# A change to a kernel

A Trainium2 kernel in Tile. Each change is traced through the code before it is run; then its result is given, and at the end why.

## The kernel

This version passes the check below.

~~~python
from contextlib import ExitStack
import concourse.bass as bass
import concourse.tile as tile
from concourse import mybir
from concourse.bass import ts
from concourse.masks import make_identity
from concourse._compat import with_exitstack
FP = mybir.dt.float32
AF = mybir.ActivationFunctionType
ALU = mybir.AluOpType
AX = mybir.AxisListType
P = 128
TB = 512
NT = TB // P
EPS = 1e-5
@with_exitstack
def kernel_body(
    ctx: ExitStack,
    tc: tile.TileContext,
    x: bass.AP,
    decay: bass.AP,
    wqT: bass.AP,
    wvT: bass.AP,
    wgT: bass.AP,
    woT: bass.AP,
    ln_g: bass.AP,
    ln_b: bass.AP,
    gate_w: bass.AP,
    w1: bass.AP,
    b1: bass.AP,
    w2: bass.AP,
    b2: bass.AP,
    out: bass.AP,
):
    nc = tc.nc
    B, L, D = x.shape
    H = decay.shape[0]
    E, _, F = w1.shape
    NC = D // P
    NF = F // P
    NB = B * L // TB
    BPS = L // TB
    DH = D // H
    xb = x.rearrange("b (n t p) d -> (b n) p t d", t=NT, p=P)
    ob = out.rearrange("b (n t p) d -> (b n) p t d", t=NT, p=P)
    const = ctx.enter_context(tc.tile_pool(name="const", bufs=1))
    work = ctx.enter_context(tc.tile_pool(name="work", bufs=2))
    small = ctx.enter_context(tc.tile_pool(name="small", bufs=2))
    ps_a = ctx.enter_context(tc.tile_pool(name="ps_a", bufs=3, space=bass.MemoryType.PSUM))
    ps_h = ctx.enter_context(tc.tile_pool(name="ps_h", bufs=3, space=bass.MemoryType.PSUM))
    ps_o = ctx.enter_context(tc.tile_pool(name="ps_o", bufs=2, space=bass.MemoryType.PSUM))
    x_tiles = {}
    def load_x(i):
        t = work.tile([P, NT, D], FP, tag="x", name=f"x_{i}", bufs=3)
        nc.sync.dma_start(out=t, in_=xb[i])
        x_tiles[i] = t
    load_x(0)
    def load_square(name, w):
        t = const.tile([P, NC, D], FP, tag=name, name=name)
        nc.sync.dma_start(out=t, in_=w.rearrange("(c p) o -> p c o", p=P))
        return t
    lam_row = const.tile([1, H], FP, tag="lam_row", name="lam_row")
    nc.scalar.dma_start(out=lam_row, in_=decay[:, 1, :].rearrange("h x -> x h"))
    wv_sb = load_square("wv_sb", wvT)
    wq_sb = load_square("wq_sb", wqT)
    wg_sb = load_square("wg_sb", wgT)
    wo_sb = load_square("wo_sb", woT)
    lng_sb = const.tile([P, NC], FP, tag="lng", name="lng_sb")
    nc.scalar.dma_start(out=lng_sb, in_=ln_g)
    lnb_sb = const.tile([P, NC], FP, tag="lnb", name="lnb_sb")
    nc.scalar.dma_start(out=lnb_sb, in_=ln_b)
    gw_sb = const.tile([P, NC, E], FP, tag="gw", name="gw_sb")
    nc.scalar.dma_start(out=gw_sb, in_=gate_w.rearrange("(c p) e -> p c e", p=P))
    b1_sb = const.tile([P, E * NF], FP, tag="b1", name="b1_sb")
    nc.scalar.dma_start(out=b1_sb, in_=b1)
    b2_sb = const.tile([E, D], FP, tag="b2", name="b2_sb")
    nc.scalar.dma_start(out=b2_sb, in_=b2)
    w1_sb, w2_sb = [], []
    for e in range(E):
        t = const.tile([P, NC, F], FP, tag=f"w1_{e}", name=f"w1_{e}")
        nc.scalar.dma_start(out=t, in_=w1[e].rearrange("(c p) f -> p c f", p=P))
        w1_sb.append(t)
        t = const.tile([P, NF, D], FP, tag=f"w2_{e}", name=f"w2_{e}")
        nc.scalar.dma_start(out=t, in_=w2[e].rearrange("(c p) d -> p c d", p=P))
        w2_sb.append(t)
    if NB > 1:
        load_x(1)
    ident = const.tile([P, P], FP, tag="ident", name="ident")
    make_identity(nc, ident)
    ones_d = const.tile([P, P], FP, tag="ones_d", name="ones_d")
    nc.vector.memset(ones_d, 1.0 / D)
    eps_sb = const.tile([P, 1], FP, tag="eps", name="eps_sb")
    nc.vector.memset(eps_sb, EPS)
    rank_sb = const.tile([P, NT, E], FP, tag="rank", name="rank_sb")
    for e in range(E):
        nc.vector.memset(rank_sb[:, :, e : e + 1], float(E - e))
    lam_ch = const.tile([1, H, DH], FP, tag="lam_ch", name="lam_ch")
    nc.vector.tensor_copy(lam_ch, lam_row.unsqueeze(2).broadcast_to([1, H, DH]))
    lam_flat = lam_ch.rearrange("x h d -> x (h d)")
    lam_ps = ps_a.tile([P, TB], FP, tag="pa", name="lam_ps")
    for c in range(NC):
        nc.tensor.transpose(lam_ps[:, c : c + 1], lam_flat[:, ts(c, P)], ident[:1, :1])
    lam_col = const.tile([P, NC], FP, tag="lam_col", name="lam_col")
    nc.vector.tensor_copy(lam_col, lam_ps[:, :NC])
    ones_t = const.tile([P, TB], FP, tag="ones_t", name="ones_t")
    nc.vector.memset(ones_t, 1.0)
    lam_sb = const.tile([P, NC, TB], FP, tag="lam", name="lam_sb")
    for c in range(NC):
        nc.vector.tensor_scalar_mul(lam_sb[:, c, :], ones_t, lam_col[:, c : c + 1])
    def rstd_of(var, name):
        n = var.shape[1]
        std = small.tile([P, n, 1], FP, tag="std", name=f"std_{name}")
        nc.scalar.activation(std, var, AF.Sqrt, bias=eps_sb)
        r = small.tile([P, n, 1], FP, tag="rstd", name=f"rstd_{name}")
        nc.vector.reciprocal(r, std)
        return r
    def layernorm_rows(src, dst, name):
        mv = small.tile([P, NT, 2], FP, tag="mv", name=f"mv_{name}")
        for t in range(NT):
            st = small.tile([P, 6], FP, tag="bnst", name=f"bnst_{name}_{t}", bufs=4)
            nc.vector.bn_stats(st, src[:, t, :])
            nc.vector.bn_aggr(mv[:, t, :], st)
        r = rstd_of(mv[:, :, 1:2], name)
        for t in range(NT):
            nc.vector.tensor_scalar(
                dst[:, t, :], src[:, t, :], mv[:, t, 0:1], r[:, t, :], ALU.subtract, ALU.mult
            )
    def columns_of(src, dst, name):
        for c in range(NC):
            pt = ps_a.tile([P, TB], FP, tag="pa", name=f"pt_{name}_{c}")
            for t in range(NT):
                nc.tensor.transpose(pt[:, ts(t, P)], src[:, t, ts(c, P)], ident)
            if c % 2 == 0:
                nc.vector.tensor_copy(dst[:, c, :], pt)
            else:
                nc.scalar.copy(dst[:, c, :], pt)
    def project(w, xT, o, name):
        ps = ps_a.tile([P, TB], FP, tag="pa", name=name)
        for c in range(NC):
            nc.tensor.matmul(
                ps, w[:, c, ts(o, P)], xT[:, c, :], start=(c == 0), stop=(c == NC - 1)
            )
        return ps
    def mean_over_channels(src, name):
        ps = ps_a.tile([P, TB], FP, tag="pa", name=name)
        for c in range(NC):
            nc.tensor.matmul(ps, ones_d, src[:, c, :], start=(c == 0), stop=(c == NC - 1))
        return ps
    states = {}
    routed = {}
    def attention(i):
        x_t = x_tiles.pop(i)
        xT = work.tile([P, NC, TB], FP, tag="xT", name=f"xT_{i}")
        columns_of(x_t, xT, f"x_{i}")
        yield
        state = work.tile([P, NC, TB], FP, tag="state", name=f"state_{i}")
        for o in range(NC):
            v_ps = project(wv_sb, xT, o, f"v_{i}_{o}")
            first = i % BPS == 0
            nc.vector.tensor_tensor_scan(
                state[:, o, :],
                lam_sb[:, o, :],
                v_ps,
                0.0 if first else states[i - 1][:, o, TB - 1 : TB],
                ALU.mult,
                ALU.add,
            )
        states[i] = state
        yield
        y = work.tile([P, NC, TB], FP, tag="y", name=f"y_{i}")
        for o in range(NC):
            q_ps = project(wq_sb, xT, o, f"q_{i}_{o}")
            nc.vector.tensor_tensor(y[:, o, :], q_ps, state[:, o, :], ALU.mult)
        yield
        gate = work.tile([P, NC, TB], FP, tag="gate", name=f"gate_{i}")
        for o in range(NC):
            g_ps = project(wg_sb, xT, o, f"g_{i}_{o}")
            nc.scalar.activation(gate[:, o, :], g_ps, AF.Sigmoid)
            nc.vector.tensor_tensor(gate[:, o, :], g_ps, gate[:, o, :], ALU.mult)
        yield
        mu_ps = mean_over_channels(y, f"mu_{i}")
        sq = work.tile([P, NC, TB], FP, tag="sq", name=f"sq_{i}", bufs=1)
        for c in range(NC):
            nc.vector.tensor_tensor(y[:, c, :], y[:, c, :], mu_ps, ALU.subtract)
            nc.gpsimd.tensor_tensor(sq[:, c, :], y[:, c, :], y[:, c, :], ALU.mult)
        yield
        var_ps = mean_over_channels(sq, f"var_{i}")
        rs = work.tile([P, TB], FP, tag="rs", name=f"rs_{i}", bufs=1)
        nc.scalar.activation(rs, var_ps, AF.Sqrt, bias=eps_sb)
        nc.vector.reciprocal(rs, rs)
        for c in range(NC):
            nc.vector.tensor_tensor(y[:, c, :], y[:, c, :], rs, ALU.mult)
            nc.vector.tensor_scalar(
                y[:, c, :], y[:, c, :], lng_sb[:, c : c + 1], lnb_sb[:, c : c + 1],
                ALU.mult, ALU.add,
            )
            nc.gpsimd.tensor_tensor(y[:, c, :], y[:, c, :], gate[:, c, :], ALU.mult)
        yield
        r = work.tile([P, NT, D], FP, tag="r", name=f"r_{i}", bufs=1)
        for t in range(NT):
            o_ps = ps_a.tile([P, TB], FP, tag="pa", name=f"ao_{i}_{t}")
            for c in range(NC):
                nc.tensor.matmul(
                    o_ps[:, :D], y[:, c, ts(t, P)], wo_sb[:, c, :],
                    start=(c == 0), stop=(c == NC - 1),
                )
            nc.vector.tensor_tensor(r[:, t, :], o_ps[:, :D], x_t[:, t, :], ALU.add)
        yield
        x1 = work.tile([P, NT, D], FP, tag="x1", name=f"x1_{i}")
        layernorm_rows(r, x1, f"a{i}")
        yield
        x1T = work.tile([P, NC, TB], FP, tag="x1T", name=f"x1T_{i}")
        columns_of(x1, x1T, f"x1_{i}")
        yield
        lg_ps = ps_a.tile([P, NT, E], FP, tag="pa", name=f"lg_{i}")
        for t in range(NT):
            for c in range(NC):
                nc.tensor.matmul(
                    lg_ps[:, t, :], x1T[:, c, ts(t, P)], gw_sb[:, c, :],
                    start=(c == 0), stop=(c == NC - 1),
                )
        def stat(name):
            return small.tile([P, NT, 1], FP, tag=name, name=f"{name}_{i}")
        def row(name):
            return small.tile([P, NT, E], FP, tag=name, name=f"{name}_{i}")
        def wide(s):
            return s.broadcast_to([P, NT, E])
        m = stat("m")
        nc.vector.tensor_reduce(m, lg_ps, AX.X, ALU.max)
        g = row("g")
        nc.vector.tensor_tensor(g, lg_ps, wide(m), ALU.subtract)
        nc.scalar.activation(g, g, AF.Exp)
        den = stat("den")
        nc.vector.tensor_reduce(den, g, AX.X, ALU.add)
        nc.vector.reciprocal(den, den)
        nc.vector.tensor_tensor(g, g, wide(den), ALU.mult)
        yield
        def largest(src, name):
            top = stat(f"top{name}")
            nc.vector.tensor_reduce(top, src, AX.X, ALU.max)
            eq = row(f"eq{name}")
            nc.vector.tensor_tensor(eq, src, wide(top), ALU.is_equal)
            nc.vector.tensor_tensor(eq, eq, rank_sb, ALU.mult)
            best = stat(f"best{name}")
            nc.vector.tensor_reduce(best, eq, AX.X, ALU.max)
            hot = row(f"hot{name}")
            nc.vector.tensor_tensor(hot, eq, wide(best), ALU.is_equal)
            return top, hot
        top1, hot1 = largest(g, "1")
        rest = row("rest")
        nc.vector.scalar_tensor_tensor(rest, hot1, -2.0, g, ALU.mult, ALU.add)
        top2, hot2 = largest(rest, "2")
        yield
        tot = stat("tot")
        nc.vector.tensor_tensor(tot, top1, top2, ALU.add)
        nc.vector.tensor_scalar_add(tot, tot, 1e-8)
        nc.vector.reciprocal(tot, tot)
        cw = row("cw")
        nc.vector.tensor_tensor(hot1, hot1, hot2, ALU.add)
        nc.vector.tensor_tensor(cw, g, hot1, ALU.mult)
        nc.vector.tensor_tensor(cw, cw, wide(tot), ALU.mult)
        ct_ps = ps_a.tile([E, TB], FP, tag="pa", name=f"ct_{i}")
        for t in range(NT):
            nc.tensor.transpose(ct_ps[:, ts(t, P)], cw[:, t, :], ident)
        cwT = small.tile([E, TB], FP, tag="cwT", name=f"cwT_{i}")
        nc.scalar.copy(cwT, ct_ps)
        yield
        acc = work.tile([P, NT, D], FP, tag="acc", name=f"acc_{i}")
        for t in range(NT):
            bb_ps = ps_a.tile([P, TB], FP, tag="pa", name=f"bb_{i}_{t}")
            nc.tensor.matmul(bb_ps[:, :D], cwT[:, ts(t, P)], b2_sb, start=True, stop=True)
            nc.vector.scalar_tensor_tensor(
                acc[:, t, :], x1[:, t, :], 2.0, bb_ps[:, :D], ALU.mult, ALU.add
            )
        routed[i] = (x1T, cw, acc)
    def expert_hidden(i, e, x1T):
        hT = work.tile([P, NF, TB], FP, tag="hT", name=f"hT_{i}_{e}")
        for f in range(NF):
            ph = ps_h.tile([P, TB], FP, tag="ph", name=f"ph_{i}_{e}_{f}")
            for c in range(NC):
                nc.tensor.matmul(
                    ph, w1_sb[e][:, c, ts(f, P)], x1T[:, c, :],
                    start=(c == 0), stop=(c == NC - 1),
                )
            k = e * NF + f
            nc.scalar.activation(hT[:, f, :], ph, AF.Relu, bias=b1_sb[:, k : k + 1])
        return hT
    def expert_out(i, e, hT, cw, acc):
        for t in range(NT):
            po = ps_o.tile([P, D], FP, tag="po", name=f"po_{i}_{e}_{t}")
            for f in range(NF):
                nc.tensor.matmul(
                    po, hT[:, f, ts(t, P)], w2_sb[e][:, f, :],
                    start=(f == 0), stop=(f == NF - 1),
                )
            nc.vector.scalar_tensor_tensor(
                acc[:, t, :], po, cw[:, t, e : e + 1], acc[:, t, :], ALU.mult, ALU.add
            )
        if e == E - 1:
            res = work.tile([P, NT, D], FP, tag="res", name=f"res_{i}")
            layernorm_rows(acc, res, f"f{i}")
            nc.sync.dma_start(out=ob[i], in_=res)
    for _ in attention(0):
        pass
    pending = None
    for i in range(NB):
        if i + 2 < NB:
            load_x(i + 2)
        ahead = attention(i + 1) if i + 1 < NB else iter(())
        x1T, cw, acc = routed.pop(i)
        for e in range(E):
            hT = expert_hidden(i, e, x1T)
            next(ahead, None)
            if pending is not None:
                expert_out(*pending)
            pending = (i, e, hT, cw, acc)
            next(ahead, None)
        for _ in ahead:
            pass
    expert_out(*pending)
def kernel(**inputs):
    import numpy as _np
    import concourse.bacc as _bacc
    import concourse.tile as _tile
    from concourse import mybir as _mybir
    from concourse.bass_utils import run_bass_kernel_spmd as _run
    a = {name[3:]: _np.asarray(v) for name, v in inputs.items()}
    def columns(v):
        return v.reshape(-1, P).T
    laid = {
        "x": a["attn_x"],
        "decay": a["attn_decay"],
        "wqT": a["attn_Wq"].T,
        "wvT": a["attn_Wv"].T,
        "wgT": a["attn_Wg"].T,
        "woT": a["attn_Wo"].T,
        "ln_g": columns(a["attn_ln_g"]),
        "ln_b": columns(a["attn_ln_b"]),
        "gate_w": a["ffn_gate_W"],
        "w1": a["ffn_W1"],
        "b1": columns(a["ffn_b1"]),
        "w2": a["ffn_W2"],
        "b2": a["ffn_b2"],
    }
    nc = _bacc.Bacc("TRN2", target_bir_lowering=False, num_devices=1)
    arrays, args = {}, []
    for name, v in laid.items():
        v = _np.ascontiguousarray(v)
        arrays[f"in_{name}_dram"] = v
        args.append(nc.dram_tensor(f"in_{name}_dram", v.shape, _mybir.dt.from_np(v.dtype), kind="ExternalInput").ap())
    args.append(nc.dram_tensor("out_0_dram", laid["x"].shape, _mybir.dt.float32, kind="ExternalOutput").ap())
    with _tile.TileContext(nc) as tc:
        kernel_body(tc, *args)
    r = _run(nc, [arrays], core_ids=[0])
    return r.results[0]["out_0_dram"]
~~~

## The check

Each version is built for the chip and then run in the instruction-level simulator with its race detector on. The run must end, and the outputs must be finite and agree with the reference within bounds. A version can fail by a data race, a semaphore race, a deadlock, NaN or inf, wrong values, a read of memory that it has not written, or a refusal by the build. The simulator fills memory that was never written with NaN and refuses most reads of bytes that still belong to an earlier tile. Tile gives a tile its slot at its first write; tiles of one tag take their slots in the order in which the code first writes them, while other ready work may be reordered; a deadlock over slots is found when the kernel is built.

## Change 1, to the kernel above

~~~diff
--- before.py
+++ after.py
@@ -2,17 +2,21 @@
 import concourse.bass as bass
 import concourse.tile as tile
 from concourse import mybir
-from concourse.bass import ts
+from concourse.bass import ds, ts
 from concourse.masks import make_identity
 from concourse._compat import with_exitstack
 FP = mybir.dt.float32
+I32 = mybir.dt.int32
 AF = mybir.ActivationFunctionType
 ALU = mybir.AluOpType
 AX = mybir.AxisListType
 P = 128
 TB = 512
 NT = TB // P
+SL = 256
+NS = SL // P
 EPS = 1e-5
+GROUPS = (12, 4)
 @with_exitstack
 def kernel_body(
     ctx: ExitStack,
@@ -41,11 +45,14 @@
     NB = B * L // TB
     BPS = L // TB
     DH = D // H
+    assert sum(GROUPS) == NB
     xb = x.rearrange("b (n t p) d -> (b n) p t d", t=NT, p=P)
     ob = out.rearrange("b (n t p) d -> (b n) p t d", t=NT, p=P)
     const = ctx.enter_context(tc.tile_pool(name="const", bufs=1))
     work = ctx.enter_context(tc.tile_pool(name="work", bufs=2))
     small = ctx.enter_context(tc.tile_pool(name="small", bufs=2))
+    slot = ctx.enter_context(tc.tile_pool(name="slot", bufs=2))
+    dram = ctx.enter_context(tc.tile_pool(name="dram", bufs=1, space=bass.MemoryType.DRAM))
     ps_a = ctx.enter_context(tc.tile_pool(name="ps_a", bufs=3, space=bass.MemoryType.PSUM))
     ps_h = ctx.enter_context(tc.tile_pool(name="ps_h", bufs=3, space=bass.MemoryType.PSUM))
     ps_o = ctx.enter_context(tc.tile_pool(name="ps_o", bufs=2, space=bass.MemoryType.PSUM))
@@ -54,46 +61,40 @@
         t = work.tile([P, NT, D], FP, tag="x", name=f"x_{i}", bufs=3)
         nc.sync.dma_start(out=t, in_=xb[i])
         x_tiles[i] = t
-    load_x(0)
     def load_square(name, w):
         t = const.tile([P, NC, D], FP, tag=name, name=name)
-        nc.sync.dma_start(out=t, in_=w.rearrange("(c p) o -> p c o", p=P))
+        nc.scalar.dma_start(out=t, in_=w.rearrange("(c p) o -> p c o", p=P))
         return t
+    load_x(0)
     lam_row = const.tile([1, H], FP, tag="lam_row", name="lam_row")
     nc.scalar.dma_start(out=lam_row, in_=decay[:, 1, :].rearrange("h x -> x h"))
     wv_sb = load_square("wv_sb", wvT)
     wq_sb = load_square("wq_sb", wqT)
     wg_sb = load_square("wg_sb", wgT)
-    wo_sb = load_square("wo_sb", woT)
     lng_sb = const.tile([P, NC], FP, tag="lng", name="lng_sb")
     nc.scalar.dma_start(out=lng_sb, in_=ln_g)
     lnb_sb = const.tile([P, NC], FP, tag="lnb", name="lnb_sb")
     nc.scalar.dma_start(out=lnb_sb, in_=ln_b)
+    load_x(1)
+    wo_sb = load_square("wo_sb", woT)
     gw_sb = const.tile([P, NC, E], FP, tag="gw", name="gw_sb")
     nc.scalar.dma_start(out=gw_sb, in_=gate_w.rearrange("(c p) e -> p c e", p=P))
-    b1_sb = const.tile([P, E * NF], FP, tag="b1", name="b1_sb")
-    nc.scalar.dma_start(out=b1_sb, in_=b1)
-    b2_sb = const.tile([E, D], FP, tag="b2", name="b2_sb")
-    nc.scalar.dma_start(out=b2_sb, in_=b2)
-    w1_sb, w2_sb = [], []
-    for e in range(E):
-        t = const.tile([P, NC, F], FP, tag=f"w1_{e}", name=f"w1_{e}")
-        nc.scalar.dma_start(out=t, in_=w1[e].rearrange("(c p) f -> p c f", p=P))
-        w1_sb.append(t)
-        t = const.tile([P, NF, D], FP, tag=f"w2_{e}", name=f"w2_{e}")
-        nc.scalar.dma_start(out=t, in_=w2[e].rearrange("(c p) d -> p c d", p=P))
-        w2_sb.append(t)
-    if NB > 1:
-        load_x(1)
     ident = const.tile([P, P], FP, tag="ident", name="ident")
     make_identity(nc, ident)
-    ones_d = const.tile([P, P], FP, tag="ones_d", name="ones_d")
-    nc.vector.memset(ones_d, 1.0 / D)
-    eps_sb = const.tile([P, 1], FP, tag="eps", name="eps_sb")
-    nc.vector.memset(eps_sb, EPS)
+    ones = const.tile([P, P], FP, tag="ones", name="ones")
+    nc.vector.memset(ones, 1.0)
+    tri = const.tile([P, P], FP, tag="tri", name="tri")
+    nc.gpsimd.affine_select(
+        out=tri, in_=ones, compare_op=ALU.is_gt, fill=0.0, base=0,
+        pattern=[[1, P]], channel_multiplier=-1,
+    )
+    half_neg = const.tile([P, NT, 1], FP, tag="half_neg", name="half_neg")
+    nc.vector.memset(half_neg, -0.5)
     rank_sb = const.tile([P, NT, E], FP, tag="rank", name="rank_sb")
     for e in range(E):
         nc.vector.memset(rank_sb[:, :, e : e + 1], float(E - e))
+    nc.vector.tensor_scalar_mul(lng_sb, lng_sb, 0.5)
+    nc.vector.tensor_scalar_mul(lnb_sb, lnb_sb, 0.5)
     lam_ch = const.tile([1, H, DH], FP, tag="lam_ch", name="lam_ch")
     nc.vector.tensor_copy(lam_ch, lam_row.unsqueeze(2).broadcast_to([1, H, DH]))
     lam_flat = lam_ch.rearrange("x h d -> x (h d)")
@@ -107,33 +108,55 @@
     lam_sb = const.tile([P, NC, TB], FP, tag="lam", name="lam_sb")
     for c in range(NC):
         nc.vector.tensor_scalar_mul(lam_sb[:, c, :], ones_t, lam_col[:, c : c + 1])
-    def rstd_of(var, name):
+    MAXS = 4 + 14
+    m_tab = const.tile([1, MAXS, E], FP, tag="m_tab", name="m_tab")
+    nc.gpsimd.iota(m_tab, [[1, MAXS], [0, E]], base=0, channel_multiplier=0,
+                   allow_small_or_imprecise_dtypes=True)
+    e_tab = const.tile([1, MAXS, E], FP, tag="e_tab", name="e_tab")
+    nc.gpsimd.iota(e_tab, [[0, MAXS], [1, E]], base=0, channel_multiplier=0,
+                   allow_small_or_imprecise_dtypes=True)
+    class Group:
+        def __init__(self, k, n_blocks):
+            self.k, self.n_blocks = k, n_blocks
+            self.cap = n_blocks * TB
+            self.dump = E * self.cap
+            rows = self.dump + SL
+            self.xs = dram.tile([rows, D], FP, tag=f"xs_{k}", name=f"xs_{k}")
+            self.ys = dram.tile([rows, D], FP, tag=f"ys_{k}", name=f"ys_{k}")
+            self.first = const.tile([P, E], FP, tag=f"first_{k}", name=f"first_{k}")
+            nc.gpsimd.iota(self.first, [[self.cap, E]], base=0, channel_multiplier=0,
+                           allow_small_or_imprecise_dtypes=True)
+            self.base = self.first
+            self.taken = const.tile([1, E], FP, tag=f"taken_{k}", name=f"taken_{k}")
+            nc.vector.memset(self.taken, 0.0)
+            self.off = const.tile([1, MAXS, E], FP, tag=f"off_{k}", name=f"off_{k}")
+            nc.vector.tensor_scalar(
+                self.off, m_tab, float(SL), float(-self.dump), ALU.mult, ALU.add
+            )
+    groups = [Group(k, n) for k, n in enumerate(GROUPS)]
+    place = {}
+    for gr in groups:
+        for j in range(gr.n_blocks):
+            place[len(place)] = (gr, j)
+    def rstd_of(var, name, eps=EPS):
         n = var.shape[1]
-        std = small.tile([P, n, 1], FP, tag="std", name=f"std_{name}")
-        nc.scalar.activation(std, var, AF.Sqrt, bias=eps_sb)
         r = small.tile([P, n, 1], FP, tag="rstd", name=f"rstd_{name}")
-        nc.vector.reciprocal(r, std)
+        nc.gpsimd.tensor_scalar(r, var, eps, 1.0, ALU.add, ALU.mult)
+        nc.gpsimd.tensor_tensor(r, r, half_neg[:, :n, :], ALU.pow)
         return r
-    def layernorm_rows(src, dst, name):
+    def row_stats(src, name):
         mv = small.tile([P, NT, 2], FP, tag="mv", name=f"mv_{name}")
         for t in range(NT):
             st = small.tile([P, 6], FP, tag="bnst", name=f"bnst_{name}_{t}", bufs=4)
-            nc.vector.bn_stats(st, src[:, t, :])
+            nc.vector.bn_stats(st, src(t))
             nc.vector.bn_aggr(mv[:, t, :], st)
-        r = rstd_of(mv[:, :, 1:2], name)
-        for t in range(NT):
-            nc.vector.tensor_scalar(
-                dst[:, t, :], src[:, t, :], mv[:, t, 0:1], r[:, t, :], ALU.subtract, ALU.mult
-            )
+        return mv
     def columns_of(src, dst, name):
         for c in range(NC):
             pt = ps_a.tile([P, TB], FP, tag="pa", name=f"pt_{name}_{c}")
             for t in range(NT):
                 nc.tensor.transpose(pt[:, ts(t, P)], src[:, t, ts(c, P)], ident)
-            if c % 2 == 0:
-                nc.vector.tensor_copy(dst[:, c, :], pt)
-            else:
-                nc.scalar.copy(dst[:, c, :], pt)
+            nc.scalar.copy(dst[:, c, :], pt)
     def project(w, xT, o, name):
         ps = ps_a.tile([P, TB], FP, tag="pa", name=name)
         for c in range(NC):
@@ -141,13 +164,9 @@
                 ps, w[:, c, ts(o, P)], xT[:, c, :], start=(c == 0), stop=(c == NC - 1)
             )
         return ps
-    def mean_over_channels(src, name):
-        ps = ps_a.tile([P, TB], FP, tag="pa", name=name)
-        for c in range(NC):
-            nc.tensor.matmul(ps, ones_d, src[:, c, :], start=(c == 0), stop=(c == NC - 1))
-        return ps
     states = {}
-    routed = {}
+    x1s, poss, wts = {}, {}, {}
+    slots = []
     def attention(i):
         x_t = x_tiles.pop(i)
         xT = work.tile([P, NC, TB], FP, tag="xT", name=f"xT_{i}")
@@ -167,7 +186,7 @@
             )
         states[i] = state
         yield
-        y = work.tile([P, NC, TB], FP, tag="y", name=f"y_{i}")
+        y = work.tile([P, NC, TB], FP, tag="y", name=f"y_{i}", bufs=1)
         for o in range(NC):
             q_ps = project(wq_sb, xT, o, f"q_{i}_{o}")
             nc.vector.tensor_tensor(y[:, o, :], q_ps, state[:, o, :], ALU.mult)
@@ -175,41 +194,63 @@
         gate = work.tile([P, NC, TB], FP, tag="gate", name=f"gate_{i}")
         for o in range(NC):
             g_ps = project(wg_sb, xT, o, f"g_{i}_{o}")
-            nc.scalar.activation(gate[:, o, :], g_ps, AF.Sigmoid)
-            nc.vector.tensor_tensor(gate[:, o, :], g_ps, gate[:, o, :], ALU.mult)
-        yield
-        mu_ps = mean_over_channels(y, f"mu_{i}")
-        sq = work.tile([P, NC, TB], FP, tag="sq", name=f"sq_{i}", bufs=1)
+            nc.scalar.activation(gate[:, o, :], g_ps, AF.Tanh, scale=0.5)
+            nc.vector.scalar_tensor_tensor(
+                gate[:, o, :], gate[:, o, :], 1.0, g_ps, ALU.add, ALU.mult
+            )
+        yield
+        yn = work.tile([P, NT, D], FP, tag="yn", name=f"yn_{i}", bufs=1)
+        yt = []
+        for t2 in range(NT // 2):
+            pt = ps_a.tile([P, 2, D], FP, tag="pa", name=f"yt_{i}_{t2}")
+            for u in range(2):
+                for c in range(NC):
+                    nc.tensor.transpose(
+                        pt[:, u, ts(c, P)], y[:, c, ts(2 * t2 + u, P)], ident
+                    )
+            yt.append(pt)
+        mv = row_stats(lambda t: yt[t // 2][:, t % 2, :], f"y{i}")
+        r = rstd_of(mv[:, :, 1:2], f"y{i}")
+        for t in range(NT):
+            nc.vector.tensor_scalar(
+                yn[:, t, :], yt[t // 2][:, t % 2, :], mv[:, t, 0:1], r[:, t, :],
+                ALU.subtract, ALU.mult,
+            )
+        yield
+        yg = work.tile([P, NC, TB], FP, tag="yg", name=f"yg_{i}", bufs=1)
         for c in range(NC):
-            nc.vector.tensor_tensor(y[:, c, :], y[:, c, :], mu_ps, ALU.subtract)
-            nc.gpsimd.tensor_tensor(sq[:, c, :], y[:, c, :], y[:, c, :], ALU.mult)
-        yield
-        var_ps = mean_over_channels(sq, f"var_{i}")
-        rs = work.tile([P, TB], FP, tag="rs", name=f"rs_{i}", bufs=1)
-        nc.scalar.activation(rs, var_ps, AF.Sqrt, bias=eps_sb)
-        nc.vector.reciprocal(rs, rs)
-        for c in range(NC):
-            nc.vector.tensor_tensor(y[:, c, :], y[:, c, :], rs, ALU.mult)
+            pt = ps_a.tile([P, TB], FP, tag="pa", name=f"yc_{i}_{c}")
+            for t in range(NT):
+                nc.tensor.transpose(pt[:, ts(t, P)], yn[:, t, ts(c, P)], ident)
+            nc.scalar.activation(
+                yg[:, c, :], pt, AF.Identity,
+                bias=lnb_sb[:, c : c + 1], scale=lng_sb[:, c : c + 1],
+            )
+            nc.gpsimd.tensor_tensor(yg[:, c, :], yg[:, c, :], gate[:, c, :], ALU.mult)
+        yield
+        rr = work.tile([P, NT, D], FP, tag="rr", name=f"rr_{i}", bufs=1)
+        for t2 in range(NT // 2):
+            o_ps = ps_a.tile([P, 2, D], FP, tag="pa", name=f"ao_{i}_{t2}")
+            for u in range(2):
+                for c in range(NC):
+                    nc.tensor.matmul(
+                        o_ps[:, u, :], yg[:, c, ts(2 * t2 + u, P)], wo_sb[:, c, :],
+                        start=(c == 0), stop=(c == NC - 1),
+                    )
+            nc.vector.tensor_tensor(
+                rr[:, 2 * t2 : 2 * t2 + 2, :], o_ps, x_t[:, 2 * t2 : 2 * t2 + 2, :], ALU.add
+            )
+        yield
+        x1 = work.tile([P, NT, D], FP, tag="x1", name=f"x1_{i}", bufs=NB)
+        mv = row_stats(lambda t: rr[:, t, :], f"a{i}")
+        r = rstd_of(mv[:, :, 1:2], f"a{i}")
+        for t in range(NT):
             nc.vector.tensor_scalar(
-                y[:, c, :], y[:, c, :], lng_sb[:, c : c + 1], lnb_sb[:, c : c + 1],
-                ALU.mult, ALU.add,
-            )
-            nc.gpsimd.tensor_tensor(y[:, c, :], y[:, c, :], gate[:, c, :], ALU.mult)
-        yield
-        r = work.tile([P, NT, D], FP, tag="r", name=f"r_{i}", bufs=1)
-        for t in range(NT):
-            o_ps = ps_a.tile([P, TB], FP, tag="pa", name=f"ao_{i}_{t}")
-            for c in range(NC):
-                nc.tensor.matmul(
-                    o_ps[:, :D], y[:, c, ts(t, P)], wo_sb[:, c, :],
-                    start=(c == 0), stop=(c == NC - 1),
-                )
-            nc.vector.tensor_tensor(r[:, t, :], o_ps[:, :D], x_t[:, t, :], ALU.add)
-        yield
-        x1 = work.tile([P, NT, D], FP, tag="x1", name=f"x1_{i}")
-        layernorm_rows(r, x1, f"a{i}")
-        yield
-        x1T = work.tile([P, NC, TB], FP, tag="x1T", name=f"x1T_{i}")
+                x1[:, t, :], rr[:, t, :], mv[:, t, 0:1], r[:, t, :], ALU.subtract, ALU.mult
+            )
+        x1s[i] = x1
+        yield
+        x1T = work.tile([P, NC, TB], FP, tag="x1T", name=f"x1T_{i}", bufs=1)
         columns_of(x1, x1T, f"x1_{i}")
         yield
         lg_ps = ps_a.tile([P, NT, E], FP, tag="pa", name=f"lg_{i}")
@@ -235,7 +276,7 @@
         nc.vector.reciprocal(den, den)
         nc.vector.tensor_tensor(g, g, wide(den), ALU.mult)
         yield
-        def largest(src, name):
+        def largest(src, name, hot):
             top = stat(f"top{name}")
             nc.vector.tensor_reduce(top, src, AX.X, ALU.max)
             eq = row(f"eq{name}")
@@ -243,81 +284,234 @@
             nc.vector.tensor_tensor(eq, eq, rank_sb, ALU.mult)
             best = stat(f"best{name}")
             nc.vector.tensor_reduce(best, eq, AX.X, ALU.max)
-            hot = row(f"hot{name}")
             nc.vector.tensor_tensor(hot, eq, wide(best), ALU.is_equal)
-            return top, hot
-        top1, hot1 = largest(g, "1")
+            return top
+        hot = small.tile([P, 2, NT, E], FP, tag="hot", name=f"hot_{i}")
+        top1 = largest(g, "1", hot[:, 0])
         rest = row("rest")
-        nc.vector.scalar_tensor_tensor(rest, hot1, -2.0, g, ALU.mult, ALU.add)
-        top2, hot2 = largest(rest, "2")
+        nc.vector.scalar_tensor_tensor(rest, hot[:, 0], -2.0, g, ALU.mult, ALU.add)
+        top2 = largest(rest, "2", hot[:, 1])
         yield
         tot = stat("tot")
         nc.vector.tensor_tensor(tot, top1, top2, ALU.add)
-        nc.vector.tensor_scalar_add(tot, tot, 1e-8)
+        nc.vector.tensor_scalar(tot, tot, 1e-8, 2.0, ALU.add, ALU.mult)
         nc.vector.reciprocal(tot, tot)
-        cw = row("cw")
-        nc.vector.tensor_tensor(hot1, hot1, hot2, ALU.add)
-        nc.vector.tensor_tensor(cw, g, hot1, ALU.mult)
-        nc.vector.tensor_tensor(cw, cw, wide(tot), ALU.mult)
-        ct_ps = ps_a.tile([E, TB], FP, tag="pa", name=f"ct_{i}")
-        for t in range(NT):
-            nc.tensor.transpose(ct_ps[:, ts(t, P)], cw[:, t, :], ident)
-        cwT = small.tile([E, TB], FP, tag="cwT", name=f"cwT_{i}")
-        nc.scalar.copy(cwT, ct_ps)
-        yield
-        acc = work.tile([P, NT, D], FP, tag="acc", name=f"acc_{i}")
-        for t in range(NT):
-            bb_ps = ps_a.tile([P, TB], FP, tag="pa", name=f"bb_{i}_{t}")
-            nc.tensor.matmul(bb_ps[:, :D], cwT[:, ts(t, P)], b2_sb, start=True, stop=True)
-            nc.vector.scalar_tensor_tensor(
-                acc[:, t, :], x1[:, t, :], 2.0, bb_ps[:, :D], ALU.mult, ALU.add
-            )
-        routed[i] = (x1T, cw, acc)
-    def expert_hidden(i, e, x1T):
-        hT = work.tile([P, NF, TB], FP, tag="hT", name=f"hT_{i}_{e}")
-        for f in range(NF):
-            ph = ps_h.tile([P, TB], FP, tag="ph", name=f"ph_{i}_{e}_{f}")
-            for c in range(NC):
-                nc.tensor.matmul(
-                    ph, w1_sb[e][:, c, ts(f, P)], x1T[:, c, :],
-                    start=(c == 0), stop=(c == NC - 1),
+        wt = small.tile([P, 2, NT, 1], FP, tag="wt", name=f"wt_{i}", bufs=NB)
+        nc.vector.tensor_tensor(wt[:, 0], top1, tot, ALU.mult)
+        nc.vector.tensor_tensor(wt[:, 1], top2, tot, ALU.mult)
+        wts[i] = wt
+        gr, j = place[i]
+        taken = row("took")
+        nc.vector.tensor_tensor(taken, hot[:, 0], hot[:, 1], ALU.add)
+        upto = small.tile([P, NT + 1, E], FP, tag="upto", name=f"upto_{i}")
+        nc.vector.memset(upto[:, 0, :], 0.0)
+        for t in range(NT):
+            nc.vector.tensor_tensor(upto[:, t + 1, :], upto[:, t, :], taken[:, t, :], ALU.add)
+        n_ps = ps_a.tile([P, NT + 1, E], FP, tag="pa", name=f"n_{i}")
+        nc.tensor.matmul(n_ps, ones, upto, start=True, stop=False)
+        nc.tensor.matmul(n_ps[:, :NT, :], tri, taken, start=False, stop=True)
+        at = row("at")
+        nc.vector.tensor_tensor(
+            at, n_ps[:, :NT, :], gr.base.unsqueeze(1).broadcast_to([P, NT, E]), ALU.add
+        )
+        base = small.tile([P, E], FP, tag=f"base", name=f"base_{i}")
+        nc.vector.tensor_tensor(base, n_ps[:, NT, :], gr.base, ALU.add)
+        gr.base = base
+        nc.vector.tensor_tensor(
+            hot, hot, at.unsqueeze(1).broadcast_to([P, 2, NT, E]), ALU.mult
+        )
+        pos = small.tile([P, 2, NT, 1], I32, tag="pos", name=f"pos_{i}", bufs=NB)
+        for k in range(2):
+            nc.vector.tensor_reduce(pos[:, k], hot[:, k], AX.X, ALU.add)
+        poss[i] = pos
+        for t in range(NT):
+            for k in range(2):
+                nc.gpsimd.indirect_dma_start(
+                    out=gr.xs,
+                    out_offset=bass.IndirectOffsetOnAxis(ap=pos[:, k, t, :], axis=0),
+                    in_=x1s[i][:, t, :],
+                    in_offset=None,
                 )
-            k = e * NF + f
-            nc.scalar.activation(hT[:, f, :], ph, AF.Relu, bias=b1_sb[:, k : k + 1])
-        return hT
-    def expert_out(i, e, hT, cw, acc):
-        for t in range(NT):
-            po = ps_o.tile([P, D], FP, tag="po", name=f"po_{i}_{e}_{t}")
+        yield
+        schedule(gr, j)
+    def schedule(gr, j):
+        last = j == gr.n_blocks - 1
+        before = max(0, 4 * j - 7)
+        n = 4 * gr.n_blocks + 7 - before if last else max(0, 4 * (j + 1) - 7) - before
+        if n == 0:
+            return
+        name = f"{gr.k}_{j}"
+        def vec(tag, dtype=FP):
+            return small.tile([1, E], dtype, tag=f"s_{tag}", name=f"{tag}_{name}")
+        def tab(tag):
+            return small.tile([1, MAXS, E], FP, tag=f"s_{tag}", name=f"{tag}_{name}")[:, :n, :]
+        def wide(v):
+            return v.unsqueeze(1).broadcast_to([1, n, E])
+        rows = vec("rows", I32)
+        nc.vector.scalar_tensor_tensor(
+            rows, gr.base[:1, :], float(SL - 1 if last else 0), gr.first[:1, :],
+            ALU.add, ALU.subtract,
+        )
+        full = vec("full", I32)
+        nc.vector.tensor_single_scalar(full, rows, SL.bit_length() - 1, ALU.logical_shift_right)
+        free = vec("free")
+        nc.vector.tensor_tensor(free, full, gr.taken, ALU.subtract)
+        upto = vec("upto")
+        nc.vector.tensor_tensor_scan(upto, ones[:1, :E], free, 0.0, ALU.mult, ALU.add)
+        below = vec("below")
+        nc.vector.tensor_tensor(below, upto, free, ALU.subtract)
+        got = tab("got")
+        nc.vector.tensor_tensor(got, wide(below), m_tab[:, :n, :], ALU.is_le)
+        past = tab("past")
+        nc.vector.tensor_tensor(past, wide(upto), m_tab[:, :n, :], ALU.is_le)
+        nc.vector.tensor_tensor(got, got, past, ALU.subtract)
+        row = vec("row")
+        nc.vector.tensor_tensor(row, gr.taken, below, ALU.subtract)
+        nc.vector.scalar_tensor_tensor(
+            row, row, float(SL), gr.first[:1, :], ALU.mult, ALU.add
+        )
+        if not last:
+            took = vec("take")
+            nc.vector.tensor_reduce(took, got.rearrange("x m e -> x e m"), AX.X, ALU.add)
+            nc.vector.tensor_tensor(gr.taken, gr.taken, took, ALU.add)
+        nc.vector.tensor_tensor(past, wide(row), gr.off[:, :n, :], ALU.add)
+        nc.vector.tensor_tensor(past, past, got, ALU.mult)
+        at = small.tile([1, MAXS, 1], FP, tag="s_at", name=f"at_{name}")[:, :n, :]
+        nc.vector.tensor_reduce(at, past, AX.X, ALU.add)
+        plan = small.tile([1, 2, MAXS, 1], I32, tag="s_plan", name=f"plan_{name}")
+        nc.vector.tensor_scalar_add(plan[:, 0, :n, :], at, float(gr.dump))
+        nc.vector.tensor_tensor(got, got, e_tab[:, :n, :], ALU.mult)
+        nc.vector.tensor_reduce(plan[:, 1, :n, :], got, AX.X, ALU.add)
+        for m in range(n):
+            slots.append((gr, f"{name}_{m}", plan, m))
+    def load_slot(s):
+        gr, name, plan, m = s
+        row = nc.values_load(
+            plan[0:1, 0, m, :], engines=[mybir.EngineType.SP],
+            min_val=0, max_val=gr.dump,
+        )
+        e = nc.values_load(
+            plan[0:1, 1, m, :], engines=[mybir.EngineType.SP], min_val=0, max_val=E - 1
+        )
+        w1_t = slot.tile([P, NC, F], FP, tag="w1", name=f"w1_{name}")
+        nc.sync.dma_start(
+            out=w1_t, in_=w1[ds(e, 1)].rearrange("o (c p) f -> p (o c) f", p=P)
+        )
+        xg = slot.tile([P, NS, D], FP, tag="xg", name=f"xg_{name}")
+        nc.sync.dma_start(out=xg, in_=gr.xs[ds(row, SL), :].rearrange("(t p) d -> p t d", p=P))
+        b1_t = slot.tile([P, NF], FP, tag="b1", name=f"b1_{name}")
+        nc.sync.dma_start(out=b1_t, in_=b1[:, ds(e * NF, NF)])
+        w2_t = slot.tile([P, NF, D], FP, tag="w2", name=f"w2_{name}")
+        nc.sync.dma_start(
+            out=w2_t, in_=w2[ds(e, 1)].rearrange("o (c p) d -> p (o c) d", p=P)
+        )
+        b2_t = slot.tile([P, 1, D], FP, tag="b2", name=f"b2_{name}")
+        nc.sync.dma_start(out=b2_t, in_=b2[ds(e, 1)].partition_broadcast(P))
+        return gr, name, row, xg, w1_t, b1_t, w2_t, b2_t
+    def slot_hidden(s):
+        gr, name, row, xg, w1_t, b1_t, w2_t, b2_t = s
+        xgT = slot.tile([P, NC, SL], FP, tag="xgT", name=f"xgT_{name}")
+        pt = ps_h.tile([P, NC, SL], FP, tag="ph", name=f"xt_{name}")
+        for c in range(NC):
+            for t in range(NS):
+                nc.tensor.transpose(pt[:, c, ts(t, P)], xg[:, t, ts(c, P)], ident)
+        nc.vector.tensor_copy(xgT, pt)
+        hT = slot.tile([P, NF, SL], FP, tag="hT", name=f"hT_{name}")
+        for f2 in range(NF // 2):
+            ph = ps_h.tile([P, 2, SL], FP, tag="ph", name=f"ph_{name}_{f2}")
+            for u in range(2):
+                f = 2 * f2 + u
+                for c in range(NC):
+                    nc.tensor.matmul(
+                        ph[:, u, :], w1_t[:, c, ts(f, P)], xgT[:, c, :],
+                        start=(c == 0), stop=(c == NC - 1),
+                    )
+                nc.scalar.activation(
+                    hT[:, f, :], ph[:, u, :], AF.Relu, bias=b1_t[:, f : f + 1]
+                )
+        return gr, name, row, hT, w2_t, b2_t
+    def slot_out(s):
+        gr, name, row, hT, w2_t, b2_t = s
+        y = slot.tile([P, NS, D], FP, tag="ysl", name=f"ysl_{name}")
+        po = ps_o.tile([P, NS, D], FP, tag="po", name=f"po_{name}")
+        for t in range(NS):
             for f in range(NF):
                 nc.tensor.matmul(
-                    po, hT[:, f, ts(t, P)], w2_sb[e][:, f, :],
+                    po[:, t, :], hT[:, f, ts(t, P)], w2_t[:, f, :],
                     start=(f == 0), stop=(f == NF - 1),
                 )
-            nc.vector.scalar_tensor_tensor(
-                acc[:, t, :], po, cw[:, t, e : e + 1], acc[:, t, :], ALU.mult, ALU.add
-            )
-        if e == E - 1:
-            res = work.tile([P, NT, D], FP, tag="res", name=f"res_{i}")
-            layernorm_rows(acc, res, f"f{i}")
-            nc.sync.dma_start(out=ob[i], in_=res)
-    for _ in attention(0):
-        pass
-    pending = None
+        nc.vector.tensor_tensor(y, po, b2_t.broadcast_to([P, NS, D]), ALU.add)
+        nc.sync.dma_start(out=gr.ys[ds(row, SL), :].rearrange("(t p) d -> p t d", p=P), in_=y)
+    def combine(i):
+        gr, _ = place[i]
+        x1, pos, wt = x1s[i], poss[i], wts[i]
+        acc = work.tile([P, NT, D], FP, tag="acc", name=f"acc_{i}", bufs=1)
+        for t in range(NT):
+            for k in range(2):
+                yk = work.tile([P, D], FP, tag=f"y{k}", name=f"y{k}_{i}_{t}", bufs=3)
+                nc.gpsimd.indirect_dma_start(
+                    out=yk,
+                    out_offset=None,
+                    in_=gr.ys,
+                    in_offset=bass.IndirectOffsetOnAxis(ap=pos[:, k, t, :], axis=0),
+                )
+                nc.vector.scalar_tensor_tensor(
+                    acc[:, t, :], yk, wt[:, k, t, :], (x1 if k == 0 else acc)[:, t, :],
+                    ALU.mult, ALU.add,
+                )
+            yield
+        mv = row_stats(lambda t: acc[:, t, :], f"f{i}")
+        r = rstd_of(mv[:, :, 1:2], f"f{i}", EPS / 4)
+        for t in range(NT):
+            nc.vector.tensor_scalar(
+                x1[:, t, :], acc[:, t, :], mv[:, t, 0:1], r[:, t, :], ALU.subtract, ALU.mult
+            )
+        nc.sync.dma_start(out=ob[i], in_=x1)
+        yield
+    ready = []
+    hidden = []
+    left = {gr.k: 4 * gr.n_blocks + 7 for gr in groups}
+    def slot_steps():
+        if slots:
+            s = load_slot(slots.pop(0))
+            hidden.append(slot_hidden(s))
+            yield
+        if len(hidden) == 2 or (hidden and not slots):
+            s = hidden.pop(0)
+            slot_out(s)
+            gr = s[0]
+            left[gr.k] -= 1
+            if left[gr.k] == 0:
+                ready.extend(combine(i) for i in place if place[i][0] is gr)
+            yield
+    def some_combining(n):
+        for _ in range(n):
+            while ready:
+                if next(ready[0], "end") is None:
+                    break
+                ready.pop(0)
     for i in range(NB):
         if i + 2 < NB:
             load_x(i + 2)
-        ahead = attention(i + 1) if i + 1 < NB else iter(())
-        x1T, cw, acc = routed.pop(i)
-        for e in range(E):
-            hT = expert_hidden(i, e, x1T)
-            next(ahead, None)
-            if pending is not None:
-                expert_out(*pending)
-            pending = (i, e, hT, cw, acc)
-            next(ahead, None)
-        for _ in ahead:
+        n_slots = min(len(slots), 6)
+        n_steps = 13
+        done = 0
+        for step, _ in enumerate(attention(i)):
+            while done < (step + 1) * n_slots // n_steps:
+                for _ in slot_steps():
+                    pass
+                done += 1
+                some_combining(4)
+        while done < n_slots:
+            for _ in slot_steps():
+                pass
+            done += 1
+            some_combining(4)
+    while slots or hidden:
+        for _ in slot_steps():
             pass
-    expert_out(*pending)
+        some_combining(6)
+    some_combining(1000)
 def kernel(**inputs):
     import numpy as _np
     import concourse.bacc as _bacc
~~~

### Trace

1. The hunks, in order.
 - Header: adds `ds`, `I32`, `SL=256`, `NS=2` and `GROUPS=(12,4)`, so NB=16.
 - Pools: adds `slot` (bufs 2) and `dram` (bufs 1).
 - Loads: weights move to the scalar queue, and the resident w1/w2/b1/b2 are removed.
 - Constants: `ones`, `tri`, `half_neg`, halved `lng_sb`/`lnb_sb`, `m_tab`, `e_tab`.
 - `Group`: DRAM tiles `xs` and `ys`, plus `first`, `taken` and `off`.
 - Norms: `rstd_of` by pow on GpSimd; the gated norm goes through row transposes.
 - Attention: `x1` gets 16 slots; positions are computed and rows are scattered into `xs`.
 - `schedule`, `load_slot`, `slot_hidden`, `slot_out`, `combine` and the driver loop are new.

2. Sizes. E is not printed, but `4*gr.n_blocks + 7` fits E=8: 512 tokens times 2 choices over 256 rows gives 4 slots a block, plus E-1. `pt = ps_a.tile([P, 2, D]` in one 2 KiB bank needs D of at most 256. With D=256, xt, yt, po and ph each hold 512 fp32, one bank, and the pools take 3+3+2=8 banks.

3. SBUF. `x1` costs 16 x 4 KiB = 64 KiB. The old version kept E copies of w1 and w2 resident; now there are two slots of each. F is not printed, so no exact total can be formed. The removed residents are of the same order as the growth, so nothing here shows a refusal.

4. Gate and gated norm. tanh(g/2)+1 times g is 2·silu(g), and `tensor_scalar_mul(lng_sb, lng_sb, 0.5)` with its `lnb_sb` twin removes the 2. Both `yt` banks live together out of three `pa` slots and are read out before `yc` needs more than the third. The GpSimd operands `mv`, `r` and `half_neg` are in SBUF, so none touches PSUM. The Trainium skill does not say whether pow is accepted there.

5. Counting matmuls. `tri` keeps j-p>0, so its transpose product counts earlier partitions. `ones` with `start=True` covers all five columns of `n_ps`; the `tri` matmul, `start=False`, adds onto four of them. By the accumulate rule in the Trainium skill (PSUM), those bits are set by the first matmul, so the addition holds. Positions are unique within an expert, because a token picks an expert at most once, and `cap` equals the group's tokens.

6. Slot counts for the 12-block group: j=0 gives 0, j=1 gives 1, j=2 to 10 give 4 each, and j=11 gives 4·12+7-37=18, equal to `MAXS`. The total is 55. In the small group the counts are 0, 1, 4, 18, in all 23. Before the last block, at least 4(j+1)-7 full slots exist among eight experts, so early slots are full.

7. Does a plan lose its bytes before `load_slot` reads it? Tag `s_plan` has two slots, in the order 0_11, 1_1, 1_2. Plan 0_11's 18 entries are consumed six a block in blocks 12, 13 and 14. Attention yields 12 times and `n_steps = 13`, so at the last yield 12·6//13=5 are done. `schedule` then writes 1_2 before the sixth load is issued in code.

8. Does that block for ever? The write to 1_2 waits for the release of 0_11, which needs only the SP read of entry 17. That read's predecessors on SP need w1 and xg slots freed by entries 13 and 14, whose users come earlier and do not read 1_2. Other ready work may go ahead of the blocked Vector write, so the printed lines show no cycle; it remains a risk.

9. Who writes the rows that `load_slot` reads? The only writers of `gr.xs` are the `indirect_dma_start` calls in `attention`: each scatters 128 rows, 8 per block. Group 0 therefore writes 12·512·2=12288 rows. The tile has 8·6144+256 rows, and no memset or DMA initialises it.

10. What is read? `gr.xs[ds(row, SL), :]` takes 256 rows per slot, 55 slots: 14080 rows. The real slots cover distinct rows, so at least 1792 of the row reads have no scatter behind them. Two kinds exist: the tail of an expert's partial last slot, allowed in by `float(SL - 1 if last else 0)`, and the padding slots. For padding `got` is 0, so `at` is 0 and the plan holds `gr.dump`. The dump range E·cap to E·cap+255 lies past every position, since positions stay below `dump`.

11. Can data avoid this? If all eight counts were multiples of 256, 48 slots would be real and 7 would read dump rows. If all were partial, the tails would be unwritten. Either way entries of plan 0_11 read rows that nothing wrote, first reached in block 12 or 13.

12. Does the value stay harmless? `combine` gathers only scattered positions from `ys`, so the author's scheme never uses a junk row in an output, provided the transpose passes rows through separately. That does not close the read: never-written memory is filled with NaN, and the DMA into `xg` takes it as its source. No select or mask lies between `gr.xs` and `xg`.

13. The dynamic ranges in DRAM: Tile orders scatter, slot read, `ys` store and gather through the tiles `xs` and `ys`. Row bounds: the maximum start is `dump`, and `dump + SL` equals `rows`, so the access stays inside.

14. `combine`: x1 + half the weighted sum, with eps `EPS / 4`, matches the old 2·x1 + sum after normalisation. `tot` carries the factor 2, so weights are halved. b2 is added per slot and weighted afterwards. x1 is overwritten only after `acc` has read it.

15. Weighing. The unwritten `xs` rows are certain on every schedule and are met at the final plan of group 0. The plan-slot order in steps 7 and 8 is only a possible deadlock. The forecast is a failure by reading DRAM rows that were never written; the same fault could be reported as NaN on the way. A pass would need unwritten DRAM to be tolerated because no output uses those rows.

Verdict before the run: it reads memory that it has not written, or goes out of bounds (chance of passing: 27 in 100).

### Result

The version was refused by the build.

~~~text
ValueError: Not accumulating in float32! This might be a precision bug. Fix or silence `with nc.allow_low_precision(reason=...):`
  line 547, in kernel: kernel_body(tc, *args)
  line 499, in kernel_body: for step, _ in enumerate(attention(i)):
  line 325, in attention: nc.vector.tensor_reduce(pos[:, k], hot[:, k], AX.X, ALU.add)
~~~

## Trying a fix

The build refuses `nc.vector.tensor_reduce(pos[:, k], hot[:, k], AX.X, ALU.add)` at line 325 because it adds without a float32 result. `hot` is `FP`, but change 1 allocates `pos` with `I32`, since the indirect DMAs take integer row offsets. The driver meets it at line 499 in the first block, before any slot is planned. The same slip stands in `schedule`: `plan` is `I32`, and its expert entries are written by a `tensor_reduce` with `ALU.add`. A repair can sum into float32 and convert afterwards. Each sum has at most one nonzero term, a whole number at most 49151 for `pos` and 7 for `plan` with E=8, so the conversion is exact. A new `posf` serves `pos`; `at`, already read by then, can serve `plan`. Silencing the refusal would only step round it.

~~~diff
--- before.py
+++ after.py
@@ -322,6 +322,8 @@
         )
         pos = small.tile([P, 2, NT, 1], I32, tag="pos", name=f"pos_{i}", bufs=NB)
+        posf = small.tile([P, 2, NT, 1], FP, tag="posf", name=f"posf_{i}")
         for k in range(2):
-            nc.vector.tensor_reduce(pos[:, k], hot[:, k], AX.X, ALU.add)
+            nc.vector.tensor_reduce(posf[:, k], hot[:, k], AX.X, ALU.add)
+        nc.vector.tensor_copy(pos, posf)
         poss[i] = pos
         for t in range(NT):
@@ -382,5 +384,6 @@
         nc.vector.tensor_scalar_add(plan[:, 0, :n, :], at, float(gr.dump))
         nc.vector.tensor_tensor(got, got, e_tab[:, :n, :], ALU.mult)
-        nc.vector.tensor_reduce(plan[:, 1, :n, :], got, AX.X, ALU.add)
+        nc.vector.tensor_reduce(at, got, AX.X, ALU.add)
+        nc.vector.tensor_copy(plan[:, 1, :n, :], at)
         for m in range(n):
             slots.append((gr, f"{name}_{m}", plan, m))
~~~

Both integer sums now end in float32 and a copy converts them, so this refusal should not return. `posf` adds two small slots, and `at` is overwritten only after its first reader. The unwritten rows of `gr.xs` remain, as trace steps 9 to 12 describe, and may now show as NaN or a refused read; the plan slots of step 7 could also bind. Those hidden faults weigh more than the patch's own risk. Chance of passing: 42 in 100.

The patched version produced NaN or inf.

~~~text
NonfiniteError: xs_0_136 has 2560 nan elements, 3.90625%
~~~

### A second try, on top of the first

The first fault is gone: the build finished, and a read it had hidden now stops the run, the one that trace steps 9 to 12 found. A slot reads `SL` rows of `gr.xs`; with D=256 that is 65536 elements, and the message's 2560, or 3.90625%, are the size of ten whole rows. The name points to group 0's `xs_0`; likely ten rows of an expert's partial last slot, which `float(SL - 1 if last else 0)` admits, had no scatter. Change 1 allocates `self.xs` and never initialises it. A repair must write every row before a slot can read it. Which rows stay empty depends on the data, so both groups' `xs` are zeroed whole, before any scatter. Cleaning `xg` afterwards would leave the bad read, and `ys` is gathered only at stored positions.

~~~diff
--- before.py
+++ after.py
@@ -116,4 +116,6 @@
     nc.gpsimd.iota(e_tab, [[0, MAXS], [1, E]], base=0, channel_multiplier=0,
                    allow_small_or_imprecise_dtypes=True)
+    zero = const.tile([P, 1, D], FP, tag="zero", name="zero")
+    nc.vector.memset(zero, 0.0)
     class Group:
         def __init__(self, k, n_blocks):
@@ -124,4 +126,8 @@
             self.xs = dram.tile([rows, D], FP, tag=f"xs_{k}", name=f"xs_{k}")
             self.ys = dram.tile([rows, D], FP, tag=f"ys_{k}", name=f"ys_{k}")
+            nc.sync.dma_start(
+                out=self.xs[:, :].rearrange("(t p) d -> p t d", p=P),
+                in_=zero.broadcast_to([P, rows // P, D]),
+            )
             self.first = const.tile([P, E], FP, tag=f"first_{k}", name=f"first_{k}")
             nc.gpsimd.iota(self.first, [[self.cap, E]], base=0, channel_multiplier=0,
~~~

With E=8 the row counts are 49408 and 16640, or 386 and 130 times 128, so each fill covers its tile exactly. Tile should order each fill before the scatters that overlap it, and tails and dump rows then read zeros. The new tile costs 1 KiB a partition. Open risks are acceptance of the repeated source in a DMA and, behind this fault, the gathers from the partly written `ys`. Neither looks likelier than a pass. Chance of passing: 74 in 100.

The patched version passed the check.

The run confirms both repairs together: float32 sums accepted, no unwritten row read, the repeated source allowed; it was not run on a chip. The patch cures both faults. It zeroes 66048 rows across the two groups, of which the scatters overwrite 16384, and the scatters of a group have to wait for its fill. As step 12 notes, `combine` gathers only scattered positions, so the zeros are there to end the read of unwritten rows, not to supply any output. `ys` needed no fill in this run.

## Why change 1 failed

The rule that decides the first fault comes from the message: outside `nc.allow_low_precision`, an add reduction into an `I32` tile is refused as not accumulating in float32, even where the sum is exact. Before the change the one add reduction wrote `den`, an `FP` tile, so nothing could be refused. The second rule is the check's own: memory that was never written holds NaN, and a slot reads all its 256 rows whether or not tokens fill them. A padding slot would have shown all its rows empty, so ten empty rows belong to a partial tail. The earlier kernel had no such scratch tile in DRAM: its experts worked on `x1T`, written whole by `columns_of`.

On a chip. The build refuses this version, so no program exists and nothing reaches a chip.

The trace in hindsight. Step 5 passed over the failing line. It argued that "Positions are unique within an expert" but never checked the dtype of the reduction's output, though `I32` stands in the `pos` tile two lines above `tensor_reduce`. Comparing each `ALU.add` reduction with its output tile would have found `pos` and `plan`; the other reductions write FP tiles.

Step 15 ranked the unwritten rows first, yet a build refusal precedes any run. Once the refusal was mended, the next run met the fault of steps 9 to 12, so that part of the forecast held for a later version. The deadlock that steps 7 and 8 left open did not appear in the patched version.

Step 3 called the removed residents "of the same order as the growth" without a sum; the build accepted the total.

To carry over. When a change adds a `tensor_reduce` with `ALU.add`, check the dtype of the output tile: unless `nc.allow_low_precision` silences it, the builder's float32-accumulation check refuses an I32 output even where the sum is exact. Summing into a float32 tile and converting with a copy satisfies it. When fixed-size reads go over rows that a scatter fills only in part, write the remaining rows first.
